# A change to a kernel

A Trainium2 kernel in raw Bass. Each change is traced through the code before it is run; then its result is given, and at the end why.

## The inputs

From the reference program:

~~~python
kernel_name = 'mk_conv_attn_hybrid_d2_conv_nchw512_r2_1d8b85'
~~~

The reference program's inputs, by name, type and shape:

~~~text
x: float32 [8, 256, 32, 32]
L0_conv_gn_w: float32 [256]
L0_conv_gn_b: float32 [256]
L0_conv_w_qkv: float32 [768, 256]
L0_conv_b_qkv: float32 [768]
L0_conv_w_proj: float32 [256, 256]
L0_conv_b_proj: float32 [256]
L1_attn_Wqk: float32 [256, 512]
L1_attn_bqk: float32 [512]
L1_attn_lepe_w: float32 [256, 1, 3]
L1_attn_lepe_b: float32 [256]
L1_ffn_fc1_w: float32 [1024, 256]
L1_ffn_fc1_b: float32 [1024]
L1_ffn_fc2_w: float32 [128, 1024]
L1_ffn_fc2_b: float32 [128]
~~~

## The kernel

This version passes the check below. Parts that the changes do not touch are left out, as marked.

~~~python
from contextlib import ExitStack
import numpy as np
import concourse.bass as bass
from concourse import mybir
F32 = mybir.dt.float32
F32R = mybir.dt.float32r
ALU = mybir.AluOpType
ACT = mybir.ActivationFunctionType
AX_X = mybir.AxisListType.X
P = 128
B, C, L = 8, 256, 1024
NC = C // P
NG = 2
HG, D = 4, 32
NB = L // P
HALF = 512
HID = 1024
LL = C // 2
GN_SIZE = 8
UNITS = NG * NB * HG
PHASE = NB * HG
DMA = 16
CONSTS = {}
# ... lines 24 to 30 left out
CONST_W = _at
SPREAD = CONSTS["interp"][0]
EARLY = CONSTS["ident"][0]
PARAMS = {}
# ... lines 35 to 39 left out
PARAM_W = _at
PE_FIRST = {
# ... lines 42 to 46 left out
ACT_FIRST = {
    "copy": (36, 37), "pk0": (48, 56), "apply": (40, 43), "pq1": (12, 12), "pq0": (43, 44), "pk1": (20, 22),
}
DVE_FIRST = {
# ... lines 51 to 54 left out
POOL_FIRST = {
# ... lines 56 to 58 left out
PE_STEADY = {
# ... lines 60 to 66 left out
ACT_STEADY = {
# ... lines 68 to 71 left out
DVE_STEADY = {
# ... lines 73 to 79 left out
POOL_STEADY = {
# ... lines 81 to 85 left out
PE_LAST = {
# ... lines 87 to 92 left out
ACT_LAST = {
# ... lines 94 to 97 left out
DVE_LAST = {
# ... lines 99 to 104 left out
POOL_LAST = {
# ... lines 106 to 109 left out
PE_TAIL = {
# ... lines 111 to 116 left out
ACT_TAIL = {
# ... lines 118 to 120 left out
DVE_TAIL = {
# ... lines 122 to 126 left out
POOL_TAIL = {
# ... lines 128 to 130 left out
SP_ORDER = {
# ... lines 132 to 138 left out
STEPS = {
# ... lines 140 to 144 left out
def due(engine, kind, s):
    return [(name, n) for name, slots in STEPS[engine][kind].items() for n, slot in enumerate(slots) if slot == s]
FIRST_TILES = [("gn", 0), ("pk0", 0), ("pq0", 0), ("pq0", 1), ("pk0", 1), ("pv0", 0), ("pv0", 1)]
KINDS = ["prologue", "first"] + ["steady"] * (B - 2) + ["last", "epilogue"]
QK_ORDER = [(g, is_k, half) for g in range(NG) for is_k in range(2) for half in range(2)]
QK_ORDER_TAIL = [(g, is_k, half) for g in range(NG) for is_k in (0, 1) for half in range(2)]
LATER_STEPS = [("fc2", 1), ("fc2", 2), ("fc2", 3)]
SPARE = 4
def tiles_of(kind):
    if kind == "prologue":
        return FIRST_TILES
    return [t for s in range(UNITS) for t in due("PE", kind, s) if t[0] not in ("values", "warm")]
# ... lines 157 to 177 left out
BANKS = banks()
LISTS = [[t for t in tiles_of(kind) if t not in LATER_STEPS] for kind in KINDS]
def tile_before(i, tile):
    here, number = LISTS[i + 1], BANKS[i + 1][tile]
    same = [t for t in here[:here.index(tile)] if BANKS[i + 1][t] == number]
    if same:
        return same[-1], 0
    if number >= 2 or i < 0:
        return None, 0
    return [t for t in LISTS[i] if BANKS[i][t] == number][-1], 1
SPLIT = [("pq0", 0), ("pq0", 1), ("pk0", 0), ("pk0", 1), ("pq1", 0), ("pq1", 1), ("pk1", 0), ("pk1", 1)]
def nth_split(b, tile):
    if b == 0 and tile in SPLIT[0:4]:
        return [t for t in FIRST_TILES if t in SPLIT].index(tile)
    return SPLIT.index(tile)
AHEAD = {"gn": 1, "pq0": 1, "pk0": 1, "pv0": 1, "pq1": 0, "pk1": 0, "pv1": 0}
def build(nc, x, wqkv_t, wproj_t, wqk, fc1_t, fc2_t, params, consts, out):
    with ExitStack() as ctx:
        def sb(name, shape, dt=F32):
            return ctx.enter_context(nc.sbuf_tensor(name, shape, dt))
        def sem(name):
            return ctx.enter_context(nc.semaphore(name))
# ... lines 200 to 205 left out
        w2 = sb("w2", [P, HID // P, LL])
        par = sb("par", [P, PARAM_W])
        con = sb("con", [P, CONST_W])
        xg = sb("xg", [P, NC, L])
        gn_stats = sb("gn_stats", [P, NC, 2, 6])
# ... lines 211 to 262 left out
        ps_s = [ctx.enter_context(nc.psum_tensor(f"ps_s{n}", [P, L], F32)) for n in range(2)]
        ps_o = ctx.enter_context(nc.psum_tensor("ps_o", [P, L], F32))
        work = [ctx.enter_context(nc.psum_tensor(f"work{n}", [P, HALF], F32)) for n in range(2)]
# ... lines 266 to 268 left out
        def bank(tile):
            return epilogue_banks[BANKS[writing["body"] + 1][tile]]
        def const(name):
            return con[:, CONSTS[name][0]:CONSTS[name][1]]
        def param(name, n=None):
            a, b = PARAMS[name]
            return par[:, a:b] if n is None else par[:, a + n:a + n + 1]
        const_in = sem("const_in")
        early_in = sem("early_in")
        late_in = sem("late_in")
        spread_in = sem("spread_in")
        weights_ready = sem("weights_ready")
# ... lines 281 to 344 left out
        CONST_LOADS, EARLY_LOADS, LATE_LOADS = 2 * DMA, DMA, 5 * DMA
        LACK = 16 * DMA
        READ = {
# ... lines 348 to 361 left out
        def qk_order(b):
            return QK_ORDER if b + 1 < B else QK_ORDER_TAIL
        def elus(b, *parts):
            return 8 * b + 1 + max(qk_order(b).index(p) for p in parts)
        def image_of(i, tile):
            return i + AHEAD.get(tile[0], -1)
        def first_k(b, g):
            return isinstance(b, int) and (b, g) == (0, 0)
        def key_parts(b, g):
            if first_k(b, g):
                return hi_first, lo_first
            return (hi_keys, lo_keys) if g == 0 else (hi, lo)
        def load_image(eng, b):
            eng.wait_ge(made["pk1"], 2 * b)
            eng.dma_start(xg[:, :, :], x_v[b]).then_inc(x_in, DMA)
        def stack_q(eng, b, g):
            eng.wait_ge(lo_done, 8 * b + 4 * g + 2)
            for h in range(HG):
                for row, part in enumerate((hi, hi, lo, lo)):
                    eng.dma_start(q_st[g][D * row:D * row + D, h, :].bitcast(F32),
                                 part[D * h:D * h + D, :].bitcast(F32)).then_inc(q_stacked, DMA)
        def stack_k(eng, b, g, half, done_units=None):
            hi_k, lo_k = key_parts(b, g)
            if half == 0:
                eng.wait_ge(lo_done, 8 * b + 4 * g + 4)
            elif done_units is not None:
                eng.wait_ge(scores_ready, done_units)
            else:
                eng.wait_ge(lo_done, 4)
            cols = slice(half * HALF, half * HALF + HALF)
            signal = k_stacked_b if half else k_stacked_a
            for h in range(HG):
                for row, part in enumerate((hi_k, lo_k, hi_k, lo_k)):
                    eng.dma_start(k_st[D * row:D * row + D, h, cols].bitcast(F32),
                                 part[D * h:D * h + D, cols].bitcast(F32)).then_inc(signal, DMA)
        def stack_first_k(eng, pieces, signals):
            eng.wait_ge(lo_done, 1 + nth_split(0, ("pk0", 0)))
            for h, row in pieces:
                part = (hi_first, lo_first, hi_first, lo_first)[row]
                eng.dma_start(k_st[D * row:D * row + D, h, 0:HALF].bitcast(F32),
                             part[D * h:D * h + D, 0:HALF].bitcast(F32)).then_inc(signals[h], DMA)
        def stack_first_q(eng, rows, signals):
            eng.wait_ge(lo_done, 1 + nth_split(0, ("pq0", 1)))
            for h in range(HG):
                for row in rows:
                    part = (hi, hi, lo, lo)[row]
                    eng.dma_start(q_st[0][D * row:D * row + D, h, :].bitcast(F32),
                                 part[D * h:D * h + D, :].bitcast(F32)).then_inc(signals[h], DMA)
        def turn_q(eng, b, n):
            g = (0, 1, 0, 0, 1, 1)[n]
            if n < 2:
                eng.wait_ge(q_turned[g], 2 * HG * DMA * (b + 1))
                eng.tensor_tensor(q_half[g], q_half[g], const("sin_ch"), ALU.mult).then_inc(turn_step[g], 1)
            elif n in (2, 4):
                eng.wait_ge(q_turned[g], 2 * HG * DMA * (b + 1))
                eng.wait_ge(made["den"], b + 1)
                eng.tensor_tensor(q_ch[:, g, :], q_ch[:, g, :], const("cos_ch"), ALU.mult).then_inc(turn_step[g], 1)
            else:
                eng.wait_ge(turn_step[g], 2 * (b + 1))
                eng.tensor_tensor(q_ch[:, g, :], q_ch[:, g, :], q_half[g], ALU.add).then_inc(qrot_done[g], 1)
        def add_norm(eng, b, n):
            rows = slice(2 * n, 2 * n + 2)
            eng.wait_ge(ln2_done, 4 * b + n + 1)
            eng.tensor_tensor(t2[:, rows, :], t2[:, rows, :], tok[:, rows, :], ALU.add).then_inc(r_done, 1)
        block = ctx.enter_context(nc.Block())
        def bodies(eng, prologue, body, epilogue):
            for i in range(-1, B + 1):
                kind = KINDS[i + 1]
                writing["body"] = i
                if kind == "prologue":
                    prologue()
                elif kind == "epilogue":
                    epilogue()
                else:
                    body(kind, i, kind != "first", kind != "last")
        @block.sync
        def _(sp):
            def load_residual(b):
                if not (isinstance(b, int) and b == 0):
                    sp.wait_ge(made["uT"], 4 * b)
                sp.dma_start(x1[:, :, :], x_v[b]).then_inc(xres_in, DMA)
            def half_turn(b, g):
                sp.wait_ge(elu_done, elus(b, (g, 0, 0), (g, 0, 1)))
                for h in range(HG):
                    for to, at in ((0, D // 2), (D // 2, 0)):
                        sp.dma_start(q_half[g][D * h + to:D * h + to + D // 2, :],
                                     q_ch[D * h + at:D * h + at + D // 2, g, :]).then_inc(q_turned[g], DMA)
            def spread_band(b):
                sp.wait_ge(band_done, b + 1)
                for n in range(NC):
                    for t in range(2):
                        sp.dma_start(band_rows[t:P:2, n, :], band[LL // 2 * n:LL // 2 * n + LL // 2, :])\
                          .then_inc(band_spread, DMA)
            def store(b, c):
                sp.wait_ge(out_done, 2 * b + c + 1)
                sp.dma_start(out_v[b][:, c], final[:, c, :]).then_inc(stored, DMA)
            def prologue():
                for dst, src in ((con[:, 0:EARLY], consts[:, 0:EARLY]), (par[:, :], params)):
                    sp.dma_start(dst, src).then_inc(const_in, DMA)
                for c in range(NC):
                    sp.dma_start(xg[:, c, :], x_v[0][:, c]).then_inc(x_first[c], DMA)
                sp.dma_start(w_qkv[:, :, :], wqkv_t).then_inc(early_in, DMA)
                for dst, src in ((con[:, EARLY:CONST_W], consts[:, EARLY:CONST_W]), (fc1_nat, fc1_t),
                                 (w_qk[:, :, :], wqk), (w_proj[:, :, :], wproj_t), (w2[:, :, :], fc2_t)):
                    sp.dma_start(dst, src).then_inc(late_in, DMA)
                stack_first_k(sp, [(h, row) for h in range(3) for row in (0, 1)], first_stacked)
                stack_first_q(sp, (0, 1), first_stacked)
                stack_k(sp, 0, 0, 1)
            def issue(i, name):
                if name == "late_keys0":
                    if i > 0:
                        stack_k(sp, i, 0, 1, UNITS * i)
                elif name == "queries1":
                    stack_q(sp, i, 1)
                elif name == "keys1":
                    stack_k(sp, i, 1, 0)
                elif name == "late_keys1":
                    stack_k(sp, i, 1, 1, UNITS * i + PHASE)
                elif name == "half_turn0":
                    half_turn(i - 1, 0)
                elif name == "half_turn1":
                    half_turn(i - 1, 1)
                elif name == "residual":
                    load_residual(i)
                elif name == "queries0":
                    stack_q(sp, i + 1, 0)
                elif name == "keys0":
                    stack_k(sp, i + 1, 0, 0)
                elif name == "spread":
                    spread_band(i - 1)
                elif name == "store":
                    for c in range(NC):
                        store(i - 1, c)
                elif i >= 2:
                    for c in range(NC):
                        store(i - 2, c)
            def body(kind, i, post, ahead):
                for name in SP_ORDER[kind]:
                    issue(i, name)
            def epilogue():
                sp.wait_ge(made["w1"], 2)
                sp.dma_start(con[:, SPREAD:SPREAD + P], consts[:, CONST_W:CONST_W + P]).then_inc(spread_in, DMA)
                for name in SP_ORDER["epilogue"]:
                    issue(B, name)
                sp.wait_ge(stored, NC * DMA * B)
            bodies(sp, prologue, body, epilogue)
        @block.tensor
        def _(pe):
            def claim(kind, i, tile):
                before, earlier = tile_before(i, tile)
                if before is None:
                    return
                signal, per_image, after = READ[before[0]]
                b = image_of(i - earlier, before)
                here = 1 + nth_split(b, before) if before in SPLIT else after(before[1])
                pe.wait_ge(signal, per_image * b + here)
            def scores(i, s):
                g, j, h = s // PHASE, s % PHASE // HG, s % HG
                if first_k(i, g):
                    if j == 0:
                        pe.wait_ge(first_stacked[h], (4 if h < 3 else 2) * DMA)
                        pe.wait_ge(first_stacked_pool[h], (4 if h < 3 else 2) * DMA)
                        if h == 3:
                            pe.wait_ge(first_stacked_act, 4 * DMA)
                elif s % PHASE == 0:
                    pe.wait_ge(q_stacked, 16 * DMA * (2 * i + g + 1) - LACK)
                    pe.wait_ge(k_stacked_a, 16 * DMA * (2 * i + g + 1) - LACK)
                if s % PHASE == PHASE // 2:
                    pe.wait_ge(k_stacked_b, 16 * DMA * (2 * i + g + 1))
                if s >= 2 or not (isinstance(i, int) and i == 0):
                    pe.wait_ge(probs_ready, UNITS * i + s - 1)
                for half in range(2):
                    mm = pe.matmul(ps_s[s % 2][:, half * HALF:half * HALF + HALF],
                                   k_st[:, h, j * P:j * P + P],
                                   q_st[g][:, h, half * HALF:half * HALF + HALF], start=True, stop=True)
                mm.then_inc(scores_ready, 1)
            def weigh_values(i, g, j):
                n = 2 * NB * i + NB * g + j
                pe.wait_ge(v_scaled_ready, n + 1)
                for half in range(2):
                    if j == 0 and not (isinstance(i, int) and i == 0 and g == 0):
                        pe.wait_ge(att_done, 4 * i + 2 * g - 1 + half)
                    cols = slice(half * HALF, half * HALF + HALF)
                    for h in range(HG):
                        mm = pe.matmul(ps_o[D * h:D * h + D, cols], v_scaled[:, j % 2, D * h:D * h + D],
                                       probs[:, j % 2, h, cols], start=(j == 0), stop=(j == NB - 1))
                    mm.then_inc(pv_done, 1)
            def project_heads(kind, i, tile):
                name, half = tile
                g = int(name[2])
                col = (0 if name[1] == "q" else C) + P * g
                b = image_of(i, tile)
                pe.wait_ge(gn_done, NC * (b + 1))
                for c in range(NC):
                    mm = pe.matmul(bank(tile)[:, :], w_qkv[:, c, col:col + P],
                                   xg[:, c, half * HALF:half * HALF + HALF], start=(c == 0), stop=(c == NC - 1))
                mm.then_inc(made[name], 1)
            def project_values(kind, i, tile):
                name, part = tile
                col = 2 * C + P * int(name[2])
                pe.wait_ge(gn_done, NC * (image_of(i, tile) + 1))
                for n in range(4):
                    nb = 4 * part + n
                    for c in range(NC):
                        mm = pe.matmul(bank(tile)[:, P * n:P * n + P], xg[:, c, P * nb:P * nb + P],
                                       w_qkv[:, c, col:col + P], start=(c == 0), stop=(c == NC - 1))
                mm.then_inc(made[name], 1)
            def group_means(kind, i, tile):
                pe.wait_ge(gn_math, 9 * image_of(i, tile) + 2)
                pe.matmul(bank(tile)[:, 0:2 * NC], const("gn_mean"),
                          gn_mom[:, :, :].rearrange("p c t -> p (c t)"), start=True, stop=True)\
                  .then_inc(made["gn"], 1)
            def to_tokens(tile, src):
                for n in range(2):
                    for c in range(NC):
                        nb = 2 * tile[1] + n
                        mm = pe.transpose(bank(tile)[:, C * n + P * c:C * n + P * c + P],
                                          src[:, c, P * nb:P * nb + P], const("ident"))
                mm.then_inc(made[tile[0]], 1)
            def to_channels(tile, src):
                c, half = tile[1] % 2, tile[1] // 2
                for n in range(4):
                    mm = pe.transpose(bank(tile)[:, P * n:P * n + P],
                                      src[:, 4 * half + n, P * c:P * c + P], const("ident"))
                mm.then_inc(made[tile[0]], 1)
            def post_tile(kind, i, tile):
# ... lines 588 to 674 left out
                elif name == "rows":
                    pe.wait_ge(band_done, b + 1)
                    half = slice(LL // 2 * n, LL // 2 * n + LL // 2)
                    pe.wait_ge(spread_in, DMA)
                    pe.matmul(ps[:, :], con[half, SPREAD:SPREAD + P], band[half, :], start=True, stop=True)\
                      .then_inc(made[name], 1)
                elif name == "rT":
# ... lines 682 to 698 left out
            def fold(kind, i, tile):
                claim(kind, i, tile)
                half = tile[1]
                pe.wait_ge(late_in, LATE_LOADS)
                for c in range(NC):
                    mm = pe.matmul(bank(tile)[:, :], const("interp")[:, LL * c:LL * c + LL],
                                   fc1_nat[:, c, half * HALF:half * HALF + HALF],
                                   start=(c == 0), stop=(c == NC - 1))
                mm.then_inc(made["w1"], 1)
            def warm_up(n):
                for _ in range(n):
                    pe.matmul(ps_s[1][:, 0:P], const("gn_mean"), const("gn_mean"), start=True, stop=True)
# ... lines 711 to 727 left out
            def pre_tile(kind, i, tile):
                claim(kind, i, tile)
                {"g": group_means, "q": project_heads, "k": project_heads,
                 "v": project_values}[tile[0][0 if tile[0] == "gn" else 1]](kind, i, tile)
            def prologue():
                pe.wait_ge(const_in, CONST_LOADS)
                warm_up(11)
                for tile in FIRST_TILES:
                    pre_tile("prologue", -1, tile)
                    if tile[0] == "gn":
                        warm_up(11)
                        pe.wait_ge(weights_ready, 1)
                scores(0, 0)
            def body(kind, i, post, ahead):
                for s in range(UNITS):
                    if s + 1 < UNITS:
                        scores(i, s + 1)
                    elif ahead:
                        scores(i + 1, 0)
                    for tile in due("PE", kind, s):
                        step(kind, i, tile)
            def epilogue():
                weigh_values(B - 1, NG - 1, NB - 1)
                pe.wait_ge(probs_ready, UNITS * B)
                for s in range(UNITS):
                    for tile in due("PE", "epilogue", s):
                        step("epilogue", B, tile)
            bodies(pe, prologue, body, epilogue)
        @block.scalar
        def _(act):
            def exponentials(i, s):
                j, h = s % PHASE // HG, s % HG
                if s >= 2 * HG or not (isinstance(i, int) and i == 0):
                    act.wait_ge(pv_done, 2 * (2 * NB * i + s // HG - 1))
                act.wait_ge(max_ready, UNITS * i + s + 1)
                act.activation(probs[:, j % 2, h, :], ps_s[s % 2][:, :], ACT.Exp, bias=negmax[:, s % 4:s % 4 + 1],
                               accum_out=sums[:, j % 2, h:h + 1]).then_inc(probs_ready, 1)
            def copy_attention(i, g, half):
                act.wait_ge(pv_done, 2 * (2 * NB * i + NB * (g + 1)) - 1 + half)
                if not (isinstance(i, int) and i == 0):
                    act.wait_ge(made["proj"], 4 * i)
                cols = slice(half * HALF, half * HALF + HALF)
                act.copy(att[:, g, cols], ps_o[:, cols]).then_inc(att_done, 1)
            def gn_apply(b, c):
                act.wait_ge(gn_math, 9 * b + 9)
                act.activation(xg[:, c, :], xg[:, c, :], ACT.Identity, bias=gn_sh[:, c:c + 1],
                               scale=gn_a[:, c:c + 1]).then_inc(gn_done, 1)
            def lepe_bias(b):
                act.wait_ge(made["x1T"], 4 * (b + 1))
                act.activation(x1[:, 0, :], x1[:, 0, :], ACT.Identity, bias=param("lepe_bias", 1)).then_inc(u_bias, 1)
            def high_part(i, tile):
                name, half = tile
                g, b = int(name[2]), image_of(i, tile)
                is_k = name[1] == "k"
                done = 2 * b + g
                hi_to = key_parts(b, g)[0] if is_k else hi
                if done > 0:
                    if is_k and g == 0:
                        if b == 1:
                            act.wait_ge(made["w1"], 2)
                        else:
                            act.wait_ge(made["rT"], 4 * (b - 1))
                    elif is_k:
                        act.wait_ge(q_stacked, 16 * DMA * (done + 1) - LACK)
                    elif g == 0:
                        act.wait_ge(k_stacked_b, 16 * DMA * done)
                    elif b > 0:
                        act.wait_ge(q_stacked, 16 * DMA * done - LACK)
                act.wait_ge(made[name], 2 * b + half + 1)
                act.activation(hi_to[:, half * HALF:half * HALF + HALF], bank(tile)[:, :], ACT.Identity,
                               bias=param("bk" if is_k else "bq", g)).then_inc(hi_done, 1)
            def post_tile(i, tile):
                name, n = tile
                b = image_of(i, tile)
                ps = bank(tile)
                if name == "x1T":
                    act.wait_ge(made[name], 4 * b + n + 1)
                    act.copy(tok[:, 2 * n:2 * n + 2, :], ps[:, :].rearrange("p (n c) -> p n c", n=2))\
                       .then_inc(tok_done, 1)
                elif name == "den":
                    if not (isinstance(b, int) and b == 0):
                        act.wait_ge(band_spread, 4 * DMA * b)
                    act.wait_ge(made[name], b + 1)
                    act.copy(band[:, :], ps[:, :]).then_inc(den_copied, 1)
                elif name == "lnT":
                    c, half = n % 2, n // 2
                    if not (isinstance(b, int) and b == 0):
                        act.wait_ge(stored, NC * DMA * b)
                    act.wait_ge(made[name], 4 * b + n + 1)
                    act.copy(ln_ch[:, c, 1 + half * HALF:1 + half * HALF + HALF], ps[:, :])\
                       .then_inc(ln_ch_done, 1)
                elif name == "qk":
                    g, is_k, half = qk_order(b)[n]
                    col = NG * is_k + g
                    if n >= 2:
                        act.wait_ge(elu_done, 8 * b + n - 1)
                    elif n == 0 and b + 1 < B:
                        act.wait_ge(k_stacked_b, 16 * DMA * (2 * b + 3))
                    act.wait_ge(made[name], 8 * b + n + 1)
                    act.activation(elu_e[:, n % 2, :], ps[:, :], ACT.Relu, scale=-1.0,
                                   bias=par_elu[:, 0, col:col + 1]).then_inc(elu_neg_done, 1)
                    act.wait_ge(elu_neg_done, 8 * b + n + 1)
                    act.activation(elu_e[:, n % 2, :], elu_e[:, n % 2, :], ACT.Exp, scale=-1.0)\
                       .then_inc(exp_done, 1)
                elif name == "ll":
                    act.wait_ge(made["denT"], b + 1)
                    act.wait_ge(made[name], b + 1)
                    act.copy(band[:, :], ps[:, :]).then_inc(ll_done, 1)
                elif name == "fc1":
                    act.wait_ge(made[name], 8 * b + n + 1)
                    act.activation(hid[:, n, :], ps[:, :], ACT.Gelu, bias=param("b1", n)).then_inc(gelu_done, 1)
                elif name == "rT":
                    c, half = n % 2, n // 2
                    act.wait_ge(made[name], 4 * b + n + 1)
                    act.copy(final[:, c, half * HALF:half * HALF + HALF], ps[:, :]).then_inc(r_ch_done, 1)
            def step(kind, i, tile):
                name, n = tile
                if name == "copy":
                    n = 2 * i + n // 2 - (0 if kind == "first" else 1), n % 2
                    copy_attention(n[0] // 2 if kind != "first" else i, n[0] % 2 if kind != "first" else 0, n[1])
                elif name == "bias":
                    lepe_bias(i - 1)
                elif name == "apply":
                    gn_apply(i + 1, n)
                elif tile in SPLIT:
                    high_part(i, tile)
                else:
                    post_tile(i, tile)
            def prologue():
                act.wait_ge(const_in, CONST_LOADS)
                act.activation(act_warm[:, :], const("eps")[:, 0:1], ACT.Exp)
                gn_apply(0, 0)
                act.wait_ge(weights_ready, 1)
                for tile in FIRST_TILES:
                    if tile in SPLIT:
                        high_part(-1, tile)
                stack_first_k(act, [(3, row) for row in range(4)], [first_stacked_act] * HG)
            def body(kind, i, post, ahead):
                for s in range(UNITS):
                    exponentials(i, s)
                    for tile in due("ACT", kind, s):
                        step(kind, i, tile)
            def epilogue():
                for half in range(2):
                    copy_attention(B - 1, 1, half)
                for s in range(UNITS):
                    for tile in due("ACT", "epilogue", s):
                        step("epilogue", B, tile)
            bodies(act, prologue, body, epilogue)
        @block.vector
        def _(dve):
            def carry_wait(n):
                dve.memset(wait_carrier[:, n:n + 1], 0.0)
            def maximum(i, s):
                dve.wait_ge(scores_ready, UNITS * i + s + 1)
                dve.tensor_reduce(negmax[:, s % 4:s % 4 + 1], ps_s[s % 2][:, :], AX_X, ALU.max, negate=True)\
                   .then_inc(max_ready, 1)
            def invert_sums(i, g, j):
                n = NB * g + j
                dve.wait_ge(probs_ready, UNITS * i + HG * (n + 1))
                dve.reciprocal(rsums[:, j % 2, :], sums[:, j % 2, :]).then_inc(rsums_ready, 1)
            def gn_statistics(b, n):
                c, half = n // 2, n % 2
                if isinstance(b, int) and b == 0:
                    dve.wait_ge(x_first[c], DMA)
                else:
                    dve.wait_ge(x_in, DMA * b)
                st = dve.bn_stats(gn_stats[:, c, half, :], xg[:, c, half * HALF:half * HALF + HALF])
                if n == 3:
                    st.then_inc(gn_step, 1)
            def gn_moments(b):
                dve.wait_ge(gn_step, 3 * b + 1)
                carry_wait(0)
                for c in range(NC):
                    ag = dve.bn_aggr(gn_mom[:, c, :], gn_stats[:, c, :, :].rearrange("p a s -> p (a s)"))
                ag.then_inc(gn_step, 1)
            def gn_group(b):
                dve.wait_ge(made["gn"], b + 1)
                dve.tensor_copy(gn_grp[:, :, :].rearrange("p c t -> p (c t)"), bank(("gn", 0))[:, 0:2 * NC])\
                   .then_inc(gn_step, 1)
                if isinstance(b, int) and b == 0:
                    dve.wait_ge(gn_math, 9)
                    dve.tensor_scalar(xg[:, 1, :], xg[:, 1, :], gn_a[:, 1:2], gn_sh[:, 1:2], ALU.mult, ALU.add)\
                       .then_inc(gn_done, 1)
            def low_part(i, tile):
                name, half = tile
                g, b = int(name[2]), image_of(i, tile)
                is_k = name[1] == "k"
                dve.wait_ge(hi_done, 8 * b + nth_split(b, tile) + 1)
                cols = slice(half * HALF, half * HALF + HALF)
                hi_from, lo_to = key_parts(b, g) if is_k else (hi, lo)
                dve.scalar_tensor_tensor(out=lo_to[:, cols], in0=bank(tile)[:, :],
                                         scalar=param("bk" if is_k else "bq", g),
                                         in1=hi_from[:, cols].bitcast(F32), op0=ALU.add, op1=ALU.subtract)\
                   .then_inc(lo_done, 1)
            def values(i, tile):
                name, part = tile
                g, b = int(name[2]), image_of(i, tile)
                if not (isinstance(b, int) and b == 0):
                    dve.wait_ge(v_scaled_ready, 2 * NB * (b - 1) + NB * (g + 1))
                dve.wait_ge(made[name], 2 * b + part + 1)
                bias = param("bv")[:, P * g:P * g + P].rearrange("p (o c) -> p o c", o=1)
                dve.tensor_tensor(v_tok[g][:, 4 * part:4 * part + 4, :],
                                  bank(tile)[:, :].rearrange("p (n c) -> p n c", n=4),
                                  bias.to_broadcast([P, 4, P]), ALU.add).then_inc(v_done, 1)
            def ln_statistics(b, n, src, step):
                for t in range(2):
                    st = dve.bn_stats(ln_st[:, n, t, :], src(t))
                st.then_inc(step, 1)
                dve.wait_ge(step, 8 * b + 2 * n + 1)
                carry_wait(1)
                for t in range(2):
                    ag = dve.bn_aggr(ln_mv[:, n, t, :], ln_st[:, n, t, :])
                ag.then_inc(step, 1)
            def ln_normalise(b, n, src, rsqrt, done):
                dve.wait_ge(rsqrt, 4 * b + n + 1)
                for t in range(2):
                    nm = dve.tensor_scalar(tok[:, 2 * n + t, :], src(t), ln_mv[:, n, t, 0:1],
                                           ln_rs[:, n, t:t + 1], ALU.subtract, ALU.mult)
                nm.then_inc(done, 1)
            def x1_tokens(n):
                return lambda t: tok[:, 2 * n + t, :]
            def t2_tokens(n):
                return lambda t: t2[:, 2 * n + t, :]
            def four_heads(ap):
                return ap.rearrange("p (n h d) -> p n h d", n=4, h=HG)
            def post_tile(i, tile):
# ... lines 955 to 984 left out
                    def angle(table, a, z):
                        return const(table)[:, 4 * D * half:4 * D * half + 4 * D]\
                            .rearrange("p (n o d) -> p n o d", n=4, o=1)[:, :, :, a:z].to_broadcast([P, 4, HG, z - a])
# ... lines 988 to 999 left out
                                   den[:, :, :, :].rearrange("p t k h -> p (t k h)")).then_inc(z_done, 1)
                elif name == "out":
                    g, half = n % 2, n // 2
                    dve.wait_ge(z_done, b + 1)
                    dve.wait_ge(made[name], 4 * b + n + 1)
                    z = zden[:, :, g, half, :].rearrange("p n (h o) -> p n h o", o=1)
                    dst = t2[:, 4 * half:4 * half + 4, P * g:P * g + P].rearrange("p n (h d) -> p n h d", h=HG)
                    dve.tensor_tensor(dst, four_heads(ps[:, :]), z.to_broadcast([P, 4, HG, D]), ALU.mult)\
                       .then_inc(attn_done, 1)
                elif name == "uT":
                    dve.wait_ge(attn_done, 4 * b + 2 * (n // 2) + 2)
                    dve.wait_ge(made[name], 4 * b + n + 1)
                    both = t2[:, 2 * n:2 * n + 2, :]
                    dve.tensor_tensor(both, ps[:, :].rearrange("p (n c) -> p n c", n=2), both, ALU.add)\
                       .then_inc(t2_done, 1)
                    dve.wait_ge(t2_done, 4 * b + n + 1)
                    ln_statistics(b, n, t2_tokens(n), ln2_step)
                elif name == "fc2":
                    dve.wait_ge(made[name], b + 1)
                    dve.scalar_tensor_tensor(out=band[:, :], in0=ps[:, :], scalar=param("b2"), in1=band[:, :],
                                             op0=ALU.add, op1=ALU.subtract).then_inc(band_done, 1)
                elif name in ("up", "late_up"):
                    dve.wait_ge(r_ch_done, 4 * (b + 1))
                    if b == B - 1:
                        dve.wait_ge(made["rows"], n + 1)
                        spread = bank(("rows", n))
                    else:
                        dve.wait_ge(band_spread, 4 * DMA * (b + 1))
                        spread = band_rows[:, n, :]
                    pairs = final[:, n, :].rearrange("p (m t) -> p m t", t=2)
                    rows = spread.rearrange("p (m o) -> p m o", o=1).to_broadcast([P, HALF, 2])
                    dve.scalar_tensor_tensor(out=pairs, in0=rows, scalar=0.5, in1=pairs, op0=ALU.mult, op1=ALU.add)\
                       .then_inc(out_done, 1)
            def elu(b, m):
                g, is_k, half = qk_order(b)[m]
                if is_k and g == 1:
                    dve.wait_ge(made["kT"], 4 * b + half + 1)
                dve.wait_ge(exp_done, 8 * b + m + 1)
                col = NG * is_k + g
                at = 2 * g + half
                dve.scalar_tensor_tensor(out=k_ch[:, half, :] if is_k else q_ch[:, g, half * HALF:half * HALF + HALF],
                                         in0=bank(("qk", m))[:, :],
                                         scalar=par_elu[:, 1, col:col + 1], in1=elu_e[:, m % 2, :],
                                         op0=ALU.add, op1=ALU.max,
                                         accum_out=ksum[:, at:at + 1] if is_k else None).then_inc(elu_done, 1)
            def lepe_tail(b, tap):
                if tap == 0:
                    dve.wait_ge(edges_zero, 2)
                    dve.wait_ge(ln_ch_done, 4 * (b + 1))
                    dve.wait_ge(u_bias, 1)
                else:
                    dve.wait_ge(lepe_tail_step, tap)
                dve.scalar_tensor_tensor(out=x1[:, 0, :], in0=ln_ch[:, 0, tap:tap + L],
                                         scalar=param("lepe_w", tap), in1=x1[:, 0, :],
                                         op0=ALU.mult, op1=ALU.add).then_inc(lepe_tail_step, 1)
            def step(kind, i, tile):
                name, n = tile
                b = i - 1
                if name == "invert":
                    n = 2 * NB * i + n - (0 if kind == "first" else 1)
                    invert_sums(n // (2 * NB), n // NB % NG, n % NB)
                elif name == "w1":
                    dve.wait_ge(made["w1"], n + 1)
                    dve.tensor_copy(w1[:, n * HALF:n * HALF + HALF], bank(tile)[:, :]).then_inc(weights_ready, 1)
                elif name == "norm1":
                    ln_normalise(b, n, x1_tokens(n), ln1_rsqrt, ln1_done)
                elif name == "norm2":
                    ln_normalise(b, n, t2_tokens(n), ln2_rsqrt, ln2_done)
                elif name == "add":
                    add_norm(dve, b, n)
                elif name == "lepe":
                    lepe_tail(b, n)
                elif name == "late_turn":
                    turn_q(dve, b, n + 4)
                elif name == "stats":
                    gn_statistics(i + 1, n)
                elif name == "moments":
                    gn_moments(i + 1)
                elif name == "gn":
                    gn_group(i + 1)
                elif tile in SPLIT:
                    low_part(i, tile)
                elif name in ("pv0", "pv1"):
                    values(i, tile)
                else:
                    post_tile(i, tile)
            def prologue():
                for n in range(4):
                    gn_statistics(0, n)
                gn_moments(0)
                dve.wait_ge(early_in, EARLY_LOADS)
                for c in range(NC):
                    dve.tensor_scalar(w_qkv[:, c, 0:C], w_qkv[:, c, 0:C], float(D) ** -0.5, None, ALU.mult)
                dve.tensor_scalar(param("bq"), param("bq"), float(D) ** -0.5, None, ALU.mult).then_inc(weights_ready, 1)
                dve.tensor_scalar(par_elu[:, 0, :], param("bqk"), -1.0, None, ALU.mult)
                dve.tensor_scalar(par_elu[:, 1, :], param("bqk"), 1.0, None, ALU.add)
                gn_group(0)
                for tile in FIRST_TILES[1:]:
                    if tile in SPLIT:
                        low_part(-1, tile)
                    else:
                        values(-1, tile)
            def body(kind, i, post, ahead):
                for s in range(UNITS):
                    maximum(i, s)
                    for tile in due("DVE", kind, s):
                        step(kind, i, tile)
            def epilogue():
                invert_sums(B - 1, NG - 1, NB - 1)
                for s in range(UNITS):
                    for tile in due("DVE", "epilogue", s):
                        step("epilogue", B, tile)
            bodies(dve, prologue, body, epilogue)
        @block.gpsimd
        def _(pool):
            def scale_values(i, g, j):
                n = 2 * NB * i + NB * g + j
                pool.wait_ge(v_done, 4 * i + 2 * g + 2)
                if j >= 2 or not (isinstance(i, int) and i == 0 and g == 0):
                    pool.wait_ge(pv_done, 2 * (n - 1))
                pool.wait_ge(rsums_ready, n + 1)
                r = rsums[:, j % 2, :].rearrange("p (h o) -> p h o", o=1)
                pool.tensor_tensor(v_scaled[:, j % 2, :].rearrange("p (h d) -> p h d", h=HG),
                                   v_tok[g][:, j, :].rearrange("p (h d) -> p h d", h=HG),
                                   r.to_broadcast([P, HG, D]), ALU.mult).then_inc(v_scaled_ready, 1)
            def gn_step_of(b, n, out, in0, in1, op):
                if n > 0:
                    pool.wait_ge(gn_math, 9 * b + n)
                pool.tensor_tensor(out, in0, in1, op).then_inc(gn_math, 1)
            def gn_mean_squares(b):
                pool.wait_ge(gn_step, 3 * b + 2)
                gn_step_of(b, 0, gn_sq[:, :], gn_mom[:, :, 0], gn_mom[:, :, 0], ALU.mult)
                gn_step_of(b, 1, gn_mom[:, :, 1], gn_mom[:, :, 1], gn_sq[:, :], ALU.add)
            def gn_affine(b):
                mean, square = gn_grp[:, :, 0], gn_grp[:, :, 1]
                pool.wait_ge(gn_step, 3 * b + 3)
                gn_step_of(b, 2, gn_sq[:, :], mean, mean, ALU.mult)
                gn_step_of(b, 3, gn_var[:, :], square, gn_sq[:, :], ALU.subtract)
                gn_step_of(b, 4, gn_var[:, :], gn_var[:, :], const("eps"), ALU.add)
                gn_step_of(b, 5, gn_rs[:, :], gn_var[:, :], const("minus_half")[:, 0:NC], ALU.pow)
                gn_step_of(b, 6, gn_a[:, :], gn_rs[:, :], param("gn_w"), ALU.mult)
                gn_step_of(b, 7, gn_ma[:, :], mean, gn_a[:, :], ALU.mult)
                gn_step_of(b, 8, gn_sh[:, :], param("gn_b"), gn_ma[:, :], ALU.subtract)
            def rsqrt(step, b, n, done):
                pool.wait_ge(step, 8 * b + 2 * n + 2)
                pool.tensor_tensor(ln_var[:, n, :], ln_mv[:, n, :, 1], const("eps"), ALU.add).then_inc(eps_added, 1)
                pool.wait_ge(eps_added, 8 * b + (4 if step is ln2_step else 0) + n + 1)
                pool.tensor_tensor(ln_rs[:, n, :], ln_var[:, n, :], const("minus_half")[:, 0:2], ALU.pow)\
                    .then_inc(done, 1)
            def carry_wait():
                pool.tensor_tensor(pool_carrier[:, :], const("eps")[:, 0:1], const("eps")[:, 0:1], ALU.add)
            def lepe(kind, b, m):
                m_all = m + 6 if kind == "epilogue" else m
                c, tap = m_all // 6, m_all % 6 // 2
                if m == 0:
                    pool.wait_ge(ln_ch_done, 4 * (b + 1))
                    pool.wait_ge(made["x1T"], 4 * (b + 1))
                    if not (isinstance(b, int) and b == 0):
                        pool.wait_ge(out_done, 2 * b)
                    carry_wait()
                else:
                    pool.wait_ge(lepe_step, 12 * b + m)
                    if m % 2 == 0:
                        carry_wait()
                if m % 2 == 0:
                    pool.tensor_scalar(lepe_product, ln_ch[:, c, tap:tap + L], param("lepe_w", 3 * c + tap),
                                       param("lepe_bias", 3 * c + tap), ALU.mult, ALU.add).then_inc(lepe_step, 1)
                else:
                    pool.tensor_tensor(x1[:, c, :], x1[:, c, :], lepe_product, ALU.add).then_inc(lepe_step, 1)
            def pair_sums(b, n):
                rows = slice(2 * n, 2 * n + 2)
                pool.wait_ge(ln2_done, 4 * b + n + 1)
                pool.tensor_tensor(csum[:, rows, :], tok[:, rows, 0:C:2], tok[:, rows, 1:C:2], ALU.add)\
                    .then_inc(csum_done, 1)
            def mean_keys(b):
                pool.wait_ge(kmean_zero, 1)
                pool.wait_ge(elu_done, 8 * b + 8)
                pool.tensor_tensor(ksum_g[:, :], ksum[:, 0:4:2], ksum[:, 1:4:2], ALU.add).then_inc(ksum_done, 1)
                pool.wait_ge(ksum_done, b + 1)
                for g in range(NG):
                    pool.tensor_tensor(kmean[:, g, 0:HG], const("head_mean"),
                                       ksum_g[:, g:g + 1].to_broadcast([P, HG]), ALU.mult)\
                        .then_inc(kmean_done, 1)
# ... lines 1183 to 1207 left out
            def prologue():
                for col in (0, L + 1):
                    pool.memset(ln_ch[:, :, col:col + 1], 0.0).then_inc(edges_zero, 1)
                pool.memset(kmean[:, :, :], 0.0).then_inc(kmean_zero, 1)
                pool.wait_ge(const_in, CONST_LOADS)
                gn_mean_squares(0)
                gn_affine(0)
                stack_first_k(pool, [(h, row) for h in range(3) for row in (2, 3)], first_stacked_pool)
                stack_first_q(pool, (2, 3), first_stacked_pool)
            def body(kind, i, post, ahead):
                for s in range(UNITS):
                    for name, n in due("POOL", kind, s):
                        step(kind, i, name, n)
            def epilogue():
                scale_values(B - 1, NG - 1, NB - 1)
                for s in range(UNITS):
                    for name, n in due("POOL", "epilogue", s):
                        step("epilogue", B, name, n)
            bodies(pool, prologue, body, epilogue)
def constants():
    p = np.arange(P)
    con = {n: np.zeros((P, b - a), np.float32) for n, (a, b) in CONSTS.items()}
    con["ident"][p, p] = 1
    con["gn_mean"][:] = (p[:, None] // GN_SIZE == p[None, :] // GN_SIZE) / GN_SIZE
    con["head_mask"][:] = (p[:, None] // D == p[None, :] // D) / L
    con["head_mean"][:] = (p[:, None] // D == np.arange(HG)[None, :]) / L
    con["pair_rows"][:] = 0.5 * (p[:, None] // 2 == np.arange(P // 2)[None, :])
    pos = np.linspace(0.0, 1.0, C, dtype=np.float32) * np.float32(LL - 1)
    i0 = np.clip(np.floor(pos).astype(np.int32), 0, LL - 2)
# ... lines 1237 to 1239 left out
    interp[np.arange(C), i0 + 1] = w
    con["interp"][:] = interp.reshape(NC, P, LL).transpose(1, 0, 2).reshape(P, NC * LL)
    con["minus_half"][:] = -0.5
    con["eps"][:] = 1e-5
    inv_freq = (1.0 / np.float32(10000.0) ** (np.arange(0, D, 2, dtype=np.float32) / np.float32(D))).astype(np.float32)
    freqs = np.outer(np.arange(L, dtype=np.float32), inv_freq).astype(np.float32)
    emb = np.concatenate([freqs, freqs], axis=-1)
    turn = np.where(np.arange(D) < D // 2, -1, 1).astype(np.float32)[None, :]
    for name, table in (("cos", np.cos(emb)), ("sin", turn * np.sin(emb))):
        con[name + "_tok"][:] = table.reshape(NB, P, D).transpose(1, 0, 2).reshape(P, NB * D)
        con[name + "_ch"][:] = np.tile(table.T, (HG, 1))
    spread = (p[:, None] % (P // 2) == p[None, :] // 2).astype(np.float32)
    return np.ascontiguousarray(np.concatenate([con[n] for n in CONSTS] + [spread], axis=1))
def kernel(x, L0_conv_gn_w, L0_conv_gn_b, L0_conv_w_qkv, L0_conv_b_qkv, L0_conv_w_proj, L0_conv_b_proj,
           L1_attn_Wqk, L1_attn_bqk, L1_attn_lepe_w, L1_attn_lepe_b, L1_ffn_fc1_w, L1_ffn_fc1_b,
# ... lines 1255 to 1257 left out
    def halves(a):
        a = np.asarray(a)
        return np.ascontiguousarray(a.reshape(-1, P, a.shape[-1]).transpose(1, 0, 2))
    def columns(a):
        return np.asarray(a).reshape(-1, P).T
# ... lines 1263 to 1268 left out
    lepe_bias = lepe_bias.reshape(P, NC * 3)
    par = {"bq": columns(b_qkv[0]), "bk": columns(b_qkv[1]), "bproj": columns(L0_conv_b_proj),
           "bqk": columns(L1_attn_bqk), "lepe_w": lepe_w, "lepe_bias": lepe_bias,
           "b1": columns(L1_ffn_fc1_b), "b2": columns(L1_ffn_fc2_b), "gn_w": columns(L0_conv_gn_w),
           "gn_b": columns(L0_conv_gn_b), "bv": np.broadcast_to(b_qkv[2][None, :], (P, C))}
    arrays = {
        "x": np.ascontiguousarray(x),
        "wqkv_t": halves(w_qkv.T), "wproj_t": halves(np.asarray(L0_conv_w_proj).T), "wqk": halves(L1_attn_Wqk),
        "fc1_t": halves(np.asarray(L1_ffn_fc1_w).T), "fc2_t": halves(np.asarray(L1_ffn_fc2_w).T),
        "params": np.ascontiguousarray(np.concatenate([par[n] for n in PARAMS], axis=1)),
        "consts": constants(),
    }
    nc = bacc.Bacc("TRN2", target_bir_lowering=False, num_devices=1)
    args = [nc.dram_tensor("in_" + n, a.shape, mybir.dt.from_np(a.dtype), kind="ExternalInput").ap()
            for n, a in arrays.items()]
    args.append(nc.dram_tensor("out_x", (B, C, 32, 32), F32, kind="ExternalOutput").ap())
# ... lines 1285 to 1288 left out
~~~

## The check

Each version is built for the chip and then run in the instruction-level simulator with its race detector on. The run must end, and the outputs must be finite and agree with the reference within bounds. A version can fail by a data race, a semaphore race, a deadlock, NaN or inf, wrong values, a read of memory that it has not written, or a refusal by the build. The simulator fills memory that was never written with NaN and refuses most reads of bytes that still belong to an earlier tile. The race detector takes semaphore waits and drains, with what follows from them, as order. Queue order serves between TensorE's matmuls and transposes, except in the row-tile case below; on another engine it does not order a compute instruction's write after an earlier compute instruction's read, whatever the distance. It also counts as data races, when nothing orders them, two engines on one PSUM bank and 32-partition quadrant, reads included; two matmuls from different row tiles of one tiling mode into one bank and quadrant; and two Pool instructions in which different Q7 cores both read or both write the same 16 partitions, the cores being counted from each operand's start partition. A wait on an engine's compute instruction covers its earlier compute instructions. Most reads of SBUF or PSUM bytes last written under another tensor's name are refused, padding included.

## Change 1, to the kernel above

~~~diff
--- before.py
+++ after.py
@@ -456,8 +456,6 @@
                 sp.wait_ge(out_done, 2 * b + c + 1)
                 sp.dma_start(out_v[b][:, c], final[:, c, :]).then_inc(stored, DMA)
             def prologue():
-                for dst, src in ((con[:, 0:EARLY], consts[:, 0:EARLY]), (par[:, :], params)):
-                    sp.dma_start(dst, src).then_inc(const_in, DMA)
                 for c in range(NC):
                     sp.dma_start(xg[:, c, :], x_v[0][:, c]).then_inc(x_first[c], DMA)
                 sp.dma_start(w_qkv[:, :, :], wqkv_t).then_inc(early_in, DMA)
@@ -854,6 +852,8 @@
                 else:
                     post_tile(i, tile)
             def prologue():
+                for dst, src in ((con[:, 0:EARLY], consts[:, 0:EARLY]), (par[:, :], params)):
+                    act.dma_start(dst, src).then_inc(const_in, DMA)
                 act.wait_ge(const_in, CONST_LOADS)
                 act.activation(act_warm[:, :], const("eps")[:, 0:1], ACT.Exp)
                 gn_apply(0, 0)
@@ -1087,6 +1087,7 @@
                 for n in range(4):
                     gn_statistics(0, n)
                 gn_moments(0)
+                dve.wait_ge(const_in, CONST_LOADS)
                 dve.wait_ge(early_in, EARLY_LOADS)
                 for c in range(NC):
                     dve.tensor_scalar(w_qkv[:, c, 0:C], w_qkv[:, c, 0:C], float(D) ** -0.5, None, ALU.mult)
~~~

### Trace

1. The diff, hunk by hunk.
 - Hunk 1 removes two `sp.dma_start` from the SP prologue: `con[:, 0:EARLY]` and `par[:, :]`, each `.then_inc(const_in, DMA)`.
 - Hunk 2 adds the same two transfers at the head of the ACT prologue, ahead of `act.wait_ge(const_in, CONST_LOADS)`.
 - Hunk 3 adds `dve.wait_ge(const_in, CONST_LOADS)` on Vector, after `gn_moments(0)` and before the `early_in` wait.
 - No buffer, bank, shape or semaphore is added.

2. The names and legality of hunk 2. `consts` and `params` are arguments of `build`, so the nested ACT `prologue` sees them; `const` and `param` are differently named helpers. The operands are fp32 DRAM to fp32 SBUF, with no cast, accumulate or transpose. The Trainium skill's DMA page states that ACT issues HWDGE transfers as SP does, for plain copies. ACT already issues such copies in `stack_first_k(act, ...)`. Legal.

3. The count on `const_in`. `CONST_LOADS` is `2 * DMA` = 32. The loop runs twice, adding 16 each, for a final value of 32. Waits at 32 stand on PE, ACT, Pool and now DVE. Can 32 be reached by something other than both transfers complete? The printed code has no other increment, and 32 is the full total, so neither partial arrivals nor a mixture of the two gives it. The semaphore is met once and never cleared in the printed lines.

4. Could ACT block itself? Its first two instructions are the DMA starts, with no wait before them; the wait on 32 follows. PE waits for 32 before `warm_up(11)`, Pool before `gn_mean_squares(0)`. DVE reaches its new wait after `gn_statistics(0, 0..3)` on `x_first[0]`, `x_first[1]` and `gn_moments(0)` on its own `gn_step` 1. Nothing ACT does before issuing depends on any of these, so there is no cycle.

5. What did the removed SP position supply? On SP the constants preceded the `x_first`, `early_in` and `late_in` transfers. Did any reader lean on `early_in` as cover for `par`? In the old DVE prologue, yes in form: `dve.tensor_scalar(param("bq"), param("bq"), ...)` came after `early_in`, with no wait on `const_in`. With the transfers on another queue `early_in` says nothing of `par`. The new wait precedes that read-modify-write, and also `par_elu[:, 0, :]` and `par_elu[:, 1, :]` from `param("bqk")`. So both the read of unwritten bytes and the write-write overlap on `bq` are closed by hunk 3.

6. DVE accesses before the new wait: `bn_stats` reads `xg`, `bn_aggr` reads `gn_stats`, `carry_wait` memsets `wait_carrier`. None reads `con` or `par`.

7. Readers elsewhere. ACT: `const("eps")` for `act_warm` and every bias come after its wait at 32; `high_part` reads the scaled `bq` after `weights_ready` 1, which DVE raises after its own const wait. Pool: `const("eps")`, `minus_half`, `gn_w`, `gn_b` follow its wait; the earlier memsets touch `ln_ch` and `kmean` only. PE: `const("gn_mean")` follows its wait. Later uses on each engine lie behind that first wait. Parts of `post_tile` and `step` are left out, but on these four engines they run after the prologue.

8. SP no longer issues these bytes; does an SP write collide? The late load covers `con[:, EARLY:CONST_W]`, disjoint from `0:EARLY`. The epilogue writes `con[:, SPREAD:SPREAD + P]`, inside interp, after `made["w1"]` 2. Those increments come from PE's `fold`, and PE passed `const_in` 32 long before, so even an interp placed in the early part would be ordered. The layout is in lines left out and need not be known.

9. The remaining SP prologue: x transfers into `xg` now lead, each on its own `x_first[c]`; `early_in` has one transfer, `late_in` five. Their counts and waits are unchanged. `stack_first_k(act, ...)` issues later on ACT into `k_st` on `first_stacked_act`, with its own `lo_done` wait; sharing the queue with the constants touches no common bytes.

10. Weighing. The riskiest access is DVE's in-place scaling of `param("bq")`, whose transfer is now on a queue unrelated to `early_in`; `dve.wait_ge(const_in, CONST_LOADS)` closes it. No arithmetic alters and no wait is circular. The forecast is that the version passes.

Verdict before the run: it passes the check (chance of passing: 95 in 100).

### Result

The version passed the check. It also gave the right result on a Trainium2 chip.

## Why change 1 passed

A near version failed with a data race:

~~~text
RaceCondition: Single-core race (core 0)
READ(par) without proper synchronization with prior op WRITE(par) that updates const_in to 32, but this READ only waited on const_in >= 0. The prior op is SDMA packets on HWDGE queue of Activation (qActDynamicHW) engines 0,1,2,3,4,5,6,7,8,9,10,11,12,13,14,15 (#1 on engine 0).
Prior Instruction I-7819 : ACT DMACopy out=[dt.float32@par_set:[[291, 128], [1, 291]]] in=[dt.float32@in_params_set:[[291, 128], [1, 291]]] queue=qActDynamicHW mode=Copy oob_is_err=True cce_op=AluOpType.bypass single_packet=False ant_dge_precooked=True  update:S[const_in]+=16
[cut]
~~~

From that version to this one:

~~~diff
--- before.py
+++ after.py
@@ -1088,4 +1088,5 @@
                     gn_statistics(0, n)
                 gn_moments(0)
+                dve.wait_ge(const_in, CONST_LOADS)
                 dve.wait_ge(early_in, EARLY_LOADS)
                 for c in range(NC):
~~~

The easiest place to break is the Vector prologue's in-place `dve.tensor_scalar(param("bq"), param("bq"), ...)`, followed by two reads of `param("bqk")`. The change moves the `par` load from SP to ACT.

Before, it shared SP's queue with the `w_qkv` load, issued later. Vector's `early_in` wait likely covered it: the Trainium skill's DMA page says a semaphore increment lands only after every earlier write from that SDMA engine, and both 128-partition transfers use all 16 engines. From ACT, nothing places the `par` write before the `w_qkv` one, so `early_in` proves nothing.

`dve.wait_ge(const_in, CONST_LOADS)` supplies the order: 32 is reached only when both ACT transfers have landed.

The near version lacks exactly this line. Its message names a READ of `par` that "only waited on const_in >= 0" against the ACT DMACopy I-7819, which brings `const_in` to 32. The message does not print the reader; the likely one is the `bq` scaling, Vector's first use of `par`. The rule that an access needs a wait that covers its load comes from the message and the check. ACT, PE and Pool already wait on 32 before their first use.

The trace in hindsight. The forecast was right. Step 5 decided it: it asked whether `early_in` had covered `par`, and found that from the ACT queue "`early_in` says nothing of `par`". The near version's message confirms this. Recounted: 2 x 16 = 32 on `const_in`, `gn_step` 1 before the moments, five `late_in` loads. Step 8 argued without the unprinted constant layout, and step 7 leaned on the partly unprinted `post_tile` and `step`; neither decided the case. The pass settles the simulator's view of the ACT issue and of the SP epilogue write to `con`; the chip run gave the right result. The near version on a chip: not run.

To carry over. When a load moves to another issuing engine's queue, list every reader or writer that relied on a later transfer's semaphore from the old queue, and check that each now waits on the moved load's own full count, on the full count of a later transfer of the new queue that uses all the SDMA engines of the load, or on an increment that follows from such a wait.
